# A change to a kernel

A Trainium2 kernel in Tile. Each change is traced through the code before it is run; then its result is given, and at the end why.

## The inputs

From the reference program:

~~~python
kernel_name = 'mk_adj_preln_d1_adj_512_d36d89'
def setup_inputs(seed: int = 0):
    np.random.seed(seed)
    _w = jnp.asarray
    def _rec_inputs():
        import jax
        import jax.numpy as jnp
        _gk = jax.random.key(seed)
        x = -0.0002928 + 1 * jax.random.normal(jax.random.fold_in(_gk, 1), (16, 1024, 512), jnp.float32)
        _w = (1.0 + jnp.arange(1024, dtype=jnp.float32)) ** -0.5
        _w = _w / _w.mean()
        _pij = jnp.clip(0.00390625 * _w[:, None] * _w[None, :], 0.0, 1.0)
        _a = jax.random.uniform(jax.random.fold_in(_gk, 2), (1024, 1024)) < _pij
        _a = jnp.logical_or(_a, jnp.eye(1024, dtype=bool))
        _af = _a.astype(jnp.float32)
        adj = _af
        return x, adj
    x, adj = _rec_inputs()
    def _L0_gnn_setup():
        import jax, jax.numpy as jnp
        import numpy as np
        B, N, D = (4, 2048, 512)
        H, HD = (8, 64)
        key = jax.random.key(seed)
        ks = jax.random.split(key, 6)
        x = jax.random.normal(ks[0], (B, N, D), dtype=jnp.float32)
        adj = (jax.random.uniform(ks[1], (N, N)) < 0.1).astype(jnp.float32)
        adj = jnp.maximum(adj, jnp.eye(N, dtype=jnp.float32))
        s = 0.02
        Wq = jax.random.normal(ks[2], (D, H * HD), dtype=jnp.float32) * s
        Wk = jax.random.normal(ks[3], (D, H * HD), dtype=jnp.float32) * s
        Wv = jax.random.normal(ks[4], (D, H * HD), dtype=jnp.float32) * s
        bq = jnp.zeros((H * HD,), dtype=jnp.float32)
        bk = jnp.zeros((H * HD,), dtype=jnp.float32)
        bv = jnp.zeros((H * HD,), dtype=jnp.float32)
        return {'x': x, 'adj': adj, 'Wq': Wq, 'bq': bq, 'Wk': Wk, 'bk': bk, 'Wv': Wv, 'bv': bv}
    _L0_gnn_all = _L0_gnn_setup()
    _L0_gnn_in = {k: v for k, v in _L0_gnn_all.items() if k in ('Wq', 'bq', 'Wk', 'bk', 'Wv', 'bv', )}
    del _L0_gnn_all
    return {
        "x": x,
        "adj": adj,
        "L0_gnn_Wq": _L0_gnn_in["Wq"],
        "L0_gnn_bq": _L0_gnn_in["bq"],
        "L0_gnn_Wk": _L0_gnn_in["Wk"],
        "L0_gnn_bk": _L0_gnn_in["bk"],
        "L0_gnn_Wv": _L0_gnn_in["Wv"],
        "L0_gnn_bv": _L0_gnn_in["bv"],
    }
~~~

## The kernel

This version passes the check below.

~~~python
from contextlib import ExitStack
import concourse.bass as bass
import concourse.tile as tile
from concourse import mybir
from concourse.bass import ts
from concourse.masks import make_identity
from concourse._compat import with_exitstack
F32 = mybir.dt.float32
I32 = mybir.dt.int32
AF = mybir.ActivationFunctionType
ALU = mybir.AluOpType
AX = mybir.AxisListType
P = 128
H = 8
HD = 64
EPS = 1e-5
BIG = 1e9
SUM_MAX = 2.0**40
SUM_MIN = 2.0**-30
CAPS = (11, 8, 6, 5, 4, 4, 3, 2)
PIECE = 5
PIECES = 17
LIST = CAPS[0] + PIECE * PIECES
UNITS = ((7, 0, 2), (6, 0, 3), (5, 0, 4), (4, 0, 4), (3, 0, 5), (2, 0, 6), (1, 0, 4), (1, 4, 4), (0, 0, 6), (-1, 0, 5), (0, 6, 5))
UMAX = max(n for _, _, n in UNITS)
SLOTS = sum(n for _, _, n in UNITS)
def main_path(tc, x, adj, Wq, bq, Wk, bk, Wv, bv, out, sums, cover):
    nc = tc.nc
    B, N, D = x.shape
    NT = N // P
    DC = D // P
    NU = len(UNITS)
    x_rows = x.rearrange("b n d -> (b n) d")
    out_rows = out.rearrange("b n d -> (b n) d")
    on = bass.IndirectOffsetOnAxis
    with ExitStack() as ctx:
        pool = lambda name, bufs=1, **k: ctx.enter_context(tc.tile_pool(name=name, bufs=bufs, **k))
        const = pool("const")
        xpool = pool("xpool", 14)
        hpool = pool("hpool", 2)
        htpool = pool("htpool", 12)
        kvpool = pool("kvpool", 3)
        gpool = pool("gpool", 3)
        work = pool("work", 2)
        small = pool("small", 4)
        wpool = pool("wpool", 3)
        dram = pool("dram", 3, space=bass.MemoryType.DRAM)
        psum = bass.MemoryType.PSUM
        ps_h = pool("ps_h", 1, space=psum)
        ps_kv = pool("ps_kv", 2, space=psum)
        ps_q = pool("ps_q", 2, space=psum)
        ps_a = pool("ps_a", 2, space=psum)
        ps_n = pool("ps_n", 1, space=psum)
        def adj_tile(name):
            return gpool.tile([P, 4, N], F32, tag="g", name=name)
        adj_a = [adj_tile(f"adj_{g}") for g in range(NT // 4)]
        for t in range(NT):
            nc.sync.dma_start(adj_a[t // 4][:, t % 4, :], adj[ts(t, P), :])
        ident = const.tile([P, P], F32, tag="ident", name="ident")
        make_identity(nc, ident)
        minus_half = const.tile([P, 1], F32, tag="mhalf", name="minus_half")
        nc.gpsimd.memset(minus_half, -0.5)
        rows = gpool.tile([P, 5, N], F32, tag="g", name="rows")
        iota, key_row, rank_row, from_end, junk = (rows[:, k, :] for k in range(5))
        nc.gpsimd.iota(iota, pattern=[[1, N]], base=0, channel_multiplier=0, allow_small_or_imprecise_dtypes=True)
        place = const.tile([P, NT], F32, tag="place", name="place")
        nc.gpsimd.iota(place, pattern=[[P, NT]], base=0, channel_multiplier=1, allow_small_or_imprecise_dtypes=True)
        below = const.tile([P, P], F32, tag="below", name="below")
        nc.vector.tensor_scalar(below, iota[:, :P], place[:, 0:1], None, op0=ALU.is_gt)
        W = {}
        bias = {}
        for name, w, vec in (("k", Wk, bk), ("v", Wv, bv), ("q", Wq, bq)):
            W[name] = const.tile([P, DC, H * HD], F32, tag="w" + name, name="w" + name)
            nc.sync.dma_start(W[name], w.rearrange("(c p) n -> p c n", p=P))
            bias[name] = const.tile([P, H * HD], F32, tag="b" + name, name=f"b{name}_rows")
            nc.sync.dma_start(bias[name], bass.AP(tensor=vec.tensor, offset=vec.offset, ap=[[0, P], [1, H * HD]]))
        degree = const.tile([P, NT], F32, tag="degree", name="degree")
        key = const.tile([P, NT], F32, tag="key", name="key")
        rank = const.tile([P, NT], F32, tag="rank", name="rank")
        perm_f = const.tile([P, NT], F32, tag="perm_f", name="perm_f")
        perm = const.tile([P, NT], I32, tag="perm", name="perm")
        for t in range(NT):
            nc.vector.tensor_scalar(
                junk, adj_a[t // 4][:, t % 4, :], 0.0, None, op0=ALU.not_equal, op1=ALU.add, accum_out=degree[:, t : t + 1]
            )
        nc.vector.scalar_tensor_tensor(key, degree, float(N), place, op0=ALU.mult, op1=ALU.subtract)
        def as_row(row, col, name):
            for half in range(2):
                pt = ps_q.tile([P, 4, P], F32, tag="q", name=f"p_{name}_{half}")
                for j in range(4):
                    t = 4 * half + j
                    nc.tensor.transpose(pt[:, j, :], col[:, t : t + 1].to_broadcast([P, P]), ident)
                nc.scalar.copy(row[:, ts(half, 512)], pt.rearrange("p j q -> p (j q)"))
        as_row(key_row, key, "key_row")
        for t in range(NT):
            nc.vector.tensor_scalar(
                junk, key_row, key[:, t : t + 1], None, op0=ALU.is_gt, op1=ALU.add, accum_out=rank[:, t : t + 1]
            )
        as_row(rank_row, rank, "rank_row")
        for t in range(NT):
            nc.vector.scalar_tensor_tensor(
                junk, rank_row, place[:, t : t + 1], iota, op0=ALU.is_equal, op1=ALU.mult, accum_out=perm_f[:, t : t + 1]
            )
            nc.vector.tensor_copy(perm[:, t : t + 1], perm_f[:, t : t + 1])
        X, HN, HT, KV, ST = {}, {}, {}, {}, {}
        def tile_at(n):
            return n // NT, NT - 1 - n % NT
        def nth(b, t):
            return b * NT + NT - 1 - t
        def load_x(n):
            b, t = tile_at(n)
            X[n] = xpool.tile([P, D], F32, tag="x", name=f"x_{b}_{t}")
            nc.gpsimd.indirect_dma_start(
                out=X[n][:], out_offset=None, in_=x_rows, in_offset=on(ap=perm[:, t : t + 1], axis=0), element_offset=b * N * D
            )
        def stats(n):
            b, t = tile_at(n)
            st = small.tile([P, nc.vector.BN_STATS_DIM], F32, tag="st", name=f"st_{b}_{t}")
            mv = small.tile([P, nc.vector.BN_AGGR_DIM], F32, tag="mv", name=f"mv_{b}_{t}")
            rstd = small.tile([P, 1], F32, tag="rstd", name=f"rstd_{b}_{t}")
            nc.vector.bn_stats(st, X[n])
            nc.vector.bn_aggr(mv, st)
            nc.vector.tensor_scalar_add(rstd, mv[:, 1:2], EPS)
            nc.gpsimd.tensor_tensor(rstd, rstd, minus_half, ALU.pow)
            ST[n] = mv, rstd
        def norm(n):
            b, t = tile_at(n)
            mv, rstd = ST.pop(n)
            shift = small.tile([P, 1], F32, tag="shift", name=f"shift_{b}_{t}")
            nc.vector.scalar_tensor_tensor(shift, mv[:, 0:1], -1.0, rstd, op0=ALU.mult, op1=ALU.mult)
            HN[n] = hpool.tile([P, D], F32, tag="h", name=f"h_{b}_{t}")
            nc.scalar.activation(HN[n], X[n], AF.Relu, bias=shift, scale=rstd)
        def flip(n):
            b, t = tile_at(n)
            hn = HN.pop(n)
            pt = ps_h.tile([P, DC, P], F32, tag="pht", name=f"pht_{b}_{t}")
            for c in range(DC):
                nc.tensor.transpose(pt[:, c, :], hn[:, ts(c, P)], ident)
            HT[n] = htpool.tile([P, DC, P], F32, tag="hT", name=f"hT_{b}_{t}")
            nc.scalar.copy(HT[n], pt)
        def project(pt, name, n):
            for c in range(DC):
                nc.tensor.matmul(pt, HT[n][:, c, :], W[name][:, c, :], start=(c == 0), stop=(c == DC - 1))
        def proj_kv(n):
            b, t = tile_at(n)
            if b not in KV:
                KV[b] = dram.tile([N, 2 * D], F32, tag="kv", name=f"kv_{b}")
            kv = kvpool.tile([P, 2, D], F32, tag="kvt", name=f"kvt_{b}_{t}")
            for j, name in enumerate("kv"):
                pt = ps_kv.tile([P, D], F32, tag="pkv", name=f"p{name}_{b}_{t}")
                project(pt, name, n)
                nc.vector.tensor_tensor(kv[:, j, :], pt, bias[name], ALU.add)
            nc.sync.dma_start(KV[b][ts(t, P), :], kv.rearrange("p j d -> p (j d)"))
        spot = const.tile([P, SLOTS], F32, tag="spot", name="spot")
        index = const.tile([P, SLOTS], I32, tag="index", name="index")
        mask = const.tile([P, SLOTS], F32, tag="mask", name="mask")
        first_col = {}
        col = 0
        for tile_, first, count in UNITS:
            first_col[tile_, first] = col
            col += count
        owner = const.tile([P, P], F32, tag="owner", name="owner")
        owner_t = const.tile([P, P], F32, tag="owner_t", name="owner_t")
        def spread(t, found):
            for tile_, first, count in UNITS:
                if tile_ == t:
                    c = first_col[t, first]
                    nc.vector.tensor_copy(spot[:, c : c + count], found[:, first : first + count])
        def make_lists():
            nc.vector.tensor_scalar(from_end, rank_row, -1.0, float(N), op0=ALU.mult, op1=ALU.add)
            adj_p = [adj_tile(f"adj_sorted_{g}") for g in range(NT // 4)]
            for t in range(NT):
                row = adj_p[t // 4][:, t % 4, :]
                nc.gpsimd.indirect_dma_start(out=row, out_offset=None, in_=adj, in_offset=on(ap=perm[:, t : t + 1], axis=0))
                nc.vector.scalar_tensor_tensor(row, row, 0.0, from_end, op0=ALU.not_equal, op1=ALU.mult)
                if t:
                    found = small.tile([P, 8], F32, tag="found", name=f"found_{t}")
                    nc.vector.max(found, row)
                    spread(t, found)
            row = adj_p[0][:, 0, :]
            found = const.tile([P, LIST + 1], F32, tag="found0", name="found_0")
            for k in range(LIST // 8):
                nc.vector.max(found[:, ts(k, 8)], row)
                if k < LIST // 8 - 1:
                    nc.vector.match_replace(row, found[:, ts(k, 8)], row, 0.0)
            spread(0, found)
            rest = found[:, CAPS[0] : LIST]
            flag = small.tile([P, PIECES], F32, tag="flag", name="flag")
            count = small.tile([P, 1], F32, tag="count", name="count")
            nc.vector.tensor_scalar(
                flag, rest.rearrange("p (c k) -> p c k", k=PIECE)[:, :, 0], 0.0, None, op0=ALU.is_gt, op1=ALU.add, accum_out=count
            )
            before = ps_n.tile([P, 1], F32, tag="n", name="p_before")
            nc.tensor.matmul(before, below, count, start=True, stop=True)
            begin = found[:, LIST : LIST + 1]
            nc.vector.tensor_copy(begin, before)
            end = small.tile([P, 1], F32, tag="end", name="end")
            nc.vector.tensor_tensor(end, begin, count, ALU.add)
            nc.vector.tensor_scalar(owner, iota[:, :P], end, None, op0=ALU.is_lt)
            nc.vector.scalar_tensor_tensor(owner, iota[:, :P], begin, owner, op0=ALU.is_ge, op1=ALU.mult)
            p_ot = ps_h.tile([P, P], F32, tag="pht", name="p_owner_t")
            nc.tensor.transpose(p_ot, owner, ident)
            nc.scalar.copy(owner_t, p_ot)
            width = LIST + 1 - CAPS[0]
            p_list = ps_n.tile([P, width], F32, tag="n", name="p_list")
            nc.tensor.matmul(p_list, owner, found[:, CAPS[0] : LIST + 1], start=True, stop=True)
            part = small.tile([P, 1], F32, tag="part", name="part")
            nc.vector.tensor_tensor(part, place[:, 0:1], p_list[:, width - 1 : width], ALU.subtract)
            pick = small.tile([P, PIECES], F32, tag="pick", name="pick")
            nc.vector.tensor_scalar(pick, iota[:, :PIECES], part, None, op0=ALU.is_equal)
            picked = small.tile([P, PIECES, PIECE], F32, tag="picked", name="picked")
            nc.vector.tensor_tensor(
                picked,
                p_list[:, : PIECES * PIECE].rearrange("p (c k) -> p c k", k=PIECE),
                pick[:, :, None].to_broadcast([P, PIECES, PIECE]),
                ALU.mult,
            )
            c = first_col[-1, 0]
            nc.vector.tensor_reduce(spot[:, c : c + PIECE], picked.rearrange("p c k -> p k c"), AX.X, ALU.add)
            at = small.tile([P, SLOTS], F32, tag="at", name="at")
            nc.vector.tensor_scalar(at, spot, -1.0, float(N), op0=ALU.mult, op1=ALU.add)
            nc.vector.tensor_scalar(index, at, float(N - 1), None, op0=ALU.min)
            nc.vector.tensor_scalar(mask, spot, 0.0, -BIG * HD**0.5, op0=ALU.is_equal, op1=ALU.mult)
            used = small.tile([P, SLOTS], F32, tag="used", name="used")
            nc.vector.tensor_scalar(used, spot, 0.0, None, op0=ALU.is_gt, op1=ALU.add, accum_out=cover[:, 0:1])
            nc.vector.tensor_reduce(cover[:, 1:2], degree, AX.X, ALU.add)
        Q, G, WT, ACC = {}, {}, {}, {}
        def queries(b, t):
            pt = ps_q.tile([P, D], F32, tag="q", name=f"pq_{b}_{t}")
            if t >= 0:
                project(pt, "q", nth(b, t))
                HT.pop(nth(b, t))
            else:
                nc.tensor.matmul(pt, owner, Q[b, 0], start=True, stop=True)
                Q[b, t] = pt
                return
            if t == 0:
                q = Q[b, t] = work.tile([P, D], F32, tag="q0", name=f"q0_{b}")
            else:
                q = Q[b, t] = pt
            nc.vector.tensor_tensor(q, pt, bias["q"], ALU.add)
        def gather(i):
            b, u = divmod(i, NU)
            t, first, count = UNITS[u]
            c = first_col[t, first]
            G[i] = gpool.tile([P, UMAX, 2, D], F32, tag="g", name=f"g_{b}_{u}")
            for s in range(count):
                nc.gpsimd.indirect_dma_start(
                    out=G[i][:, s].rearrange("p j d -> p (j d)"),
                    out_offset=None,
                    in_=KV[b][:],
                    in_offset=on(ap=index[:, c + s : c + s + 1], axis=0),
                )
        def score(i):
            b, u = divmod(i, NU)
            t, first, count = UNITS[u]
            c = first_col[t, first]
            k = G[i][:, :count, 0, :]
            nc.vector.tensor_tensor(k, k, Q[b, t][:, None, :].to_broadcast([P, count, D]), ALU.mult)
            if first == 0:
                WT[b, t] = wpool.tile([P, CAPS[t] if t >= 0 else PIECE, H], F32, tag="w" if t else "w0", name=f"w_{b}_{t}")
            w = WT[b, t][:, first : first + count, :]
            nc.vector.tensor_reduce(w, k.rearrange("p s (h d) -> p s h d", h=H), AX.X, ALU.add)
            nc.vector.tensor_tensor(w, w, mask[:, c : c + count, None].to_broadcast([P, count, H]), ALU.add)
            nc.scalar.activation(w, w, AF.Exp, scale=HD**-0.5)
        ON_ACT = ()
        def weigh(i):
            b, u = divmod(i, NU)
            t, first, count = UNITS[u]
            v = G[i][:, :count, 1, :].rearrange("p s (h d) -> p s h d", h=H)
            w = WT[b, t][:, first : first + count, :]
            if u in ON_ACT:
                for s in range(count):
                    for h in range(H):
                        nc.scalar.mul(v[:, s, h, :], v[:, s, h, :], w[:, s, h : h + 1])
            else:
                nc.vector.tensor_tensor(v, v, w[:, :, :, None].to_broadcast([P, count, H, HD]), ALU.mult)
        BY_REDUCE = (9,)
        def add_up(i):
            b, u = divmod(i, NU)
            t, first, count = UNITS[u]
            v = G.pop(i)[:, :count, 1, :]
            home = max(t, 0)
            units = [k for k, (t_, _, _) in enumerate(UNITS) if max(t_, 0) == home]
            if u == units[0]:
                ACC[b, home] = ps_a.tile([P, D], F32, tag="acc", name=f"acc_{b}_{home}")
            acc = ACC[b, home]
            if u in BY_REDUCE:
                r = work.tile([P, D], F32, tag="r", name=f"r_{b}_{u}")
                nc.vector.tensor_reduce(r, v.rearrange("p s d -> p d s"), AX.X, ALU.add)
                terms = [r]
            else:
                terms = [v[:, s, :] for s in range(count)]
            for k, term in enumerate(terms):
                nc.tensor.matmul(
                    acc,
                    owner_t if t < 0 else ident,
                    term,
                    start=(u == units[0] and k == 0),
                    stop=(u == units[-1] and k == len(terms) - 1),
                )
        def finish(b, t):
            s = sums[:, b * NT + t, :]
            nc.vector.tensor_reduce(s, WT.pop((b, t)).rearrange("p s h -> p h s"), AX.X, ALU.add)
            if t == 0:
                more = small.tile([P, H], F32, tag="more", name=f"more_{b}")
                nc.vector.tensor_reduce(more, WT.pop((b, -1)).rearrange("p s h -> p h s"), AX.X, ALU.add)
                pt = ps_n.tile([P, H], F32, tag="n", name=f"p_more_{b}")
                nc.tensor.matmul(pt, owner_t, more, start=True, stop=True)
                nc.vector.tensor_tensor(s, s, pt, ALU.add)
            nc.vector.tensor_scalar(s, s, 2.0**-60, None, op0=ALU.max)
            inv = small.tile([P, H], F32, tag="inv", name=f"inv_{b}_{t}")
            nc.vector.reciprocal(inv, s)
            o = work.tile([P, D], F32, tag="o", name=f"o_{b}_{t}")
            nc.vector.tensor_mul(
                o.rearrange("p (h d) -> p h d", h=H),
                ACC.pop((b, t)).rearrange("p (h d) -> p h d", h=H),
                inv[:, :, None].to_broadcast([P, H, HD]),
            )
            nc.gpsimd.tensor_tensor(o, o, X.pop(nth(b, t)), ALU.add)
            nc.gpsimd.indirect_dma_start(
                out=out_rows, out_offset=on(ap=perm[:, t : t + 1], axis=0), in_=o[:], in_offset=None, element_offset=b * N * D
            )
        tiles = B * NT
        done = [0]
        def ahead(n):
            if n + 3 < tiles:
                load_x(n + 3)
            if n + 2 < tiles:
                stats(n + 2)
            if n + 1 < tiles:
                flip(n + 1)
            proj_kv(n)
            if n + 2 < tiles:
                norm(n + 2)
        def go_ahead(target):
            while done[0] < min(tiles, target):
                ahead(done[0])
                done[0] += 1
        for n in range(min(3, tiles)):
            load_x(n)
        for n in range(min(2, tiles)):
            stats(n)
            norm(n)
        flip(0)
        make_lists()
        LEAD = 2
        with tc.manual_schedule(engines={mybir.EngineType.PE, mybir.EngineType.DVE, mybir.EngineType.Activation, mybir.EngineType.Pool}):
            go_ahead(NT + LEAD)
            total = B * NU
            gather(0)
            gather(1)
            queries(0, UNITS[0][0])
            passed = 0
            for i in range(total):
                b, u = divmod(i, NU)
                if u == 0:
                    passed = 0
                passed += UNITS[u][2]
                score(i)
                if i:
                    weigh(i - 1)
                go_ahead(NT * (b + 1) + LEAD + NT * passed // SLOTS)
                if i + 1 < total:
                    nb, nu = divmod(i + 1, NU)
                    nt = UNITS[nu][0]
                    if (nb, nt) not in Q:
                        queries(nb, nt)
                if i:
                    add_up(i - 1)
                if i + 2 < total:
                    gather(i + 2)
                if i:
                    pb, pu = divmod(i - 1, NU)
                    home = max(UNITS[pu][0], 0)
                    if pu == NU - 1 or max(UNITS[pu + 1][0], 0) != home:
                        finish(pb, home)
            weigh(total - 1)
            add_up(total - 1)
            finish(B - 1, 0)
def general_path(tc, x, adj, Wq, bq, Wk, bk, Wv, bv, out):
    nc = tc.nc
    B, N, D = x.shape
    NT, NH, DC = N // P, N // 512, D // P
    TH = NT // NH
    with ExitStack() as ctx:
        pool = lambda name, bufs=1, **k: ctx.enter_context(tc.tile_pool(name=name, bufs=bufs, **k))
        const = pool("g_const")
        one = pool("g_one")
        work = pool("g_work", 2)
        ps = pool("g_ps", 2, space=bass.MemoryType.PSUM)
        ident = const.tile([P, P], F32, tag="ident", name="g_ident")
        make_identity(nc, ident)
        minus_half = const.tile([P, 1], F32, tag="mhalf", name="g_minus_half")
        nc.gpsimd.memset(minus_half, -0.5)
        W, bias = {}, {}
        for name, w, vec in (("k", Wk, bk), ("q", Wq, bq), ("v", Wv, bv)):
            W[name] = const.tile([P, DC, H * HD], F32, tag="w" + name, name="g_w" + name)
            nc.sync.dma_start(W[name], w.rearrange("(c p) n -> p c n", p=P))
            if name == "v":
                bias[name] = const.tile([P, H * HD], F32, tag="bv", name="g_bv_rows")
                src = bass.AP(tensor=vec.tensor, offset=vec.offset, ap=[[0, P], [1, H * HD]])
            else:
                bias[name] = const.tile([P, DC], F32, tag="b" + name, name=f"g_b{name}_cols")
                src = vec.rearrange("(c p) -> p c", p=P)
            nc.sync.dma_start(bias[name], src)
        mask = const.tile([P, NT, N], F32, tag="mask", name="g_mask")
        for t in range(NT):
            nc.sync.dma_start(mask[:, t, :], adj[ts(t, P), :])
            nc.vector.tensor_scalar(mask[:, t, :], mask[:, t, :], 0.0, BIG, op0=ALU.is_equal, op1=ALU.mult)
        with tc.For_i(0, B, 1) as b:
            X = one.tile([P, NT, D], F32, tag="x", name="g_x")
            nc.sync.dma_start(X, x[bass.ds(b, 1), :, :].rearrange("o (t p) d -> p (o t) d", p=P))
            HT = one.tile([P, DC, N], F32, tag="hT", name="g_hT")
            for t in range(NT):
                st = work.tile([P, nc.vector.BN_STATS_DIM], F32, tag="st", name=f"g_st_{t}")
                mv = work.tile([P, nc.vector.BN_AGGR_DIM], F32, tag="mv", name=f"g_mv_{t}")
                rstd = work.tile([P, 1], F32, tag="rstd", name=f"g_rstd_{t}")
                nc.vector.bn_stats(st, X[:, t, :])
                nc.vector.bn_aggr(mv, st)
                nc.vector.tensor_scalar_add(rstd, mv[:, 1:2], EPS)
                nc.gpsimd.tensor_tensor(rstd, rstd, minus_half, ALU.pow)
                hn = work.tile([P, D], F32, tag="hn", name=f"g_hn_{t}")
                nc.vector.tensor_scalar(hn, X[:, t, :], mv[:, 0:1], rstd, op0=ALU.subtract, op1=ALU.mult)
                pt = ps.tile([P, DC, P], F32, tag="a", name=f"g_pht_{t}")
                for c in range(DC):
                    nc.tensor.transpose(pt[:, c, :], hn[:, ts(c, P)], ident)
                nc.scalar.activation(HT[:, :, ts(t, P)], pt, AF.Relu)
            QT = one.tile([P, DC, N], F32, tag="qT", name="g_qT")
            KT = one.tile([P, DC, N], F32, tag="kT", name="g_kT")
            V = one.tile([P, NT, H * HD], F32, tag="v", name="g_v")
            for name, dst in (("q", QT), ("k", KT)):
                for p in range(DC):
                    for hf in range(NH):
                        acc = ps.tile([P, 512], F32, tag="a", name=f"g_p{name}_{p}_{hf}")
                        for c in range(DC):
                            nc.tensor.matmul(acc, W[name][:, c, ts(p, P)], HT[:, c, ts(hf, 512)], start=(c == 0), stop=(c == DC - 1))
                        d, bcol = dst[:, p, ts(hf, 512)], bias[name][:, p : p + 1]
                        if name == "q":
                            nc.vector.tensor_scalar(d, acc, bcol, -(HD**-0.5), op0=ALU.add, op1=ALU.mult)
                        else:
                            nc.scalar.activation(d, acc, AF.Identity, bias=bcol)
            for t in range(NT):
                acc = ps.tile([P, 512], F32, tag="a", name=f"g_pv_{t}")
                for c in range(DC):
                    nc.tensor.matmul(acc, HT[:, c, ts(t, P)], W["v"][:, c, :], start=(c == 0), stop=(c == DC - 1))
                nc.vector.tensor_add(V[:, t, :], acc, bias["v"])
            for it in range(NT):
                inv = work.tile([P, H], F32, tag="sum", name=f"g_sum_{it}")
                o = work.tile([P, D], F32, tag="o", name=f"g_o_{it}")
                for h in range(H):
                    p, rows = h // 2, slice((h % 2) * HD, (h % 2) * HD + HD)
                    sc = ps.tile([P, NH, 512], F32, tag="s", name=f"g_s_{it}_{h}", bufs=1)
                    for hf in range(NH):
                        nc.tensor.matmul(sc[:, hf, :], QT[rows, p, ts(it, P)], KT[rows, p, ts(hf, 512)], start=True, stop=True)
                    s = work.tile([P, N], F32, tag="S", name=f"g_S_{it}_{h}")
                    nmax = work.tile([P, 1], F32, tag="nmax", name=f"g_nmax_{it}_{h}")
                    nc.vector.tensor_tensor_reduce(
                        s, sc.rearrange("p a b -> p (a b)"), mask[:, it, :], 1.0, 3.0e38, ALU.add, ALU.min, nmax
                    )
                    nc.scalar.activation(s, s, AF.Exp, bias=nmax, scale=-1.0, accum_out=inv[:, h : h + 1])
                    pt = work.tile([P, NT, P], F32, tag="PT", name=f"g_PT_{it}_{h}")
                    for g in range(NT // 4):
                        pp = ps.tile([P, 4, P], F32, tag="a", name=f"g_pt_{it}_{h}_{g}")
                        for j in range(4):
                            nc.tensor.transpose(pp[:, j, :], s[:, ts(4 * g + j, P)], ident)
                        nc.vector.tensor_copy(pt[:, 4 * g : 4 * g + 4, :], pp)
                    po = ps.tile([P, HD], F32, tag="o", name=f"g_po_{it}_{h}")
                    for t in range(NT):
                        nc.tensor.matmul(po, pt[:, t, :], V[:, t, ts(h, HD)], start=(t == 0), stop=(t == NT - 1))
                    nc.vector.tensor_copy(o[:, ts(h, HD)], po)
                nc.vector.reciprocal(inv, inv)
                nc.vector.tensor_mul(
                    o.rearrange("p (h d) -> p h d", h=H),
                    o.rearrange("p (h d) -> p h d", h=H),
                    inv[:, :, None].to_broadcast([P, H, HD]),
                )
                nc.vector.tensor_add(o, o, X[:, it, :])
                nc.sync.dma_start(out[bass.ds(b, 1), ts(it, P), :].rearrange("o p d -> p (o d)"), o)
def all_rows_fine(tc, pool, sums, cover, count):
    nc = tc.nc
    flat = sums.rearrange("p i s -> p (i s)")
    both = pool.tile([P, 4], F32, tag="c_both", name="c_both")
    nc.vector.tensor_reduce(both[:, 0:1], flat, AX.X, ALU.add)
    nc.vector.tensor_reduce(both[:, 1:2], flat, AX.X, ALU.min)
    nc.vector.tensor_scalar(both[:, 0:1], both[:, 0:1], SUM_MAX, None, op0=ALU.is_lt)
    nc.vector.tensor_scalar(both[:, 1:2], both[:, 1:2], SUM_MIN, None, op0=ALU.is_gt)
    nc.vector.tensor_copy(both[:, 2:4], cover)
    ones = pool.tile([P, 1], F32, tag="c_ones", name="c_ones")
    nc.gpsimd.memset(ones, 1.0)
    with tc.tile_pool(name="c_ps", bufs=1, space=bass.MemoryType.PSUM) as ps:
        n = ps.tile([1, 4], F32, tag="n", name="c_n")
        nc.tensor.matmul(n, ones, both, start=True, stop=True)
        got = pool.tile([1, 4], F32, tag="c_got", name="c_got")
        nc.vector.tensor_copy(got, n)
        nc.vector.tensor_tensor(got[:, 2:3], got[:, 2:3], got[:, 3:4], ALU.subtract)
        total = pool.tile([1, 1], F32, tag="c_total", name="c_total")
        nc.vector.tensor_reduce(total, got[:, 0:3], AX.X, ALU.add)
        nc.vector.tensor_scalar(count, total, 2.0 * P, None, op0=ALU.is_equal)
@with_exitstack
def gnn_attention_kernel(
    ctx: ExitStack,
    tc: tile.TileContext,
    x: bass.AP,
    adj: bass.AP,
    Wq: bass.AP,
    bq: bass.AP,
    Wk: bass.AP,
    bk: bass.AP,
    Wv: bass.AP,
    bv: bass.AP,
    out: bass.AP,
):
    B, N, D = x.shape
    keep = ctx.enter_context(tc.tile_pool(name="keep", bufs=1))
    sums = keep.tile([P, B * (N // P), H], F32, tag="sums", name="sums")
    cover = keep.tile([P, 2], F32, tag="cover", name="cover")
    main_path(tc, x, adj, Wq, bq, Wk, bk, Wv, bv, out, sums, cover)
    fine = keep.tile([1, 1], I32, tag="fine", name="fine")
    with tc.tile_pool(name="c_sb", bufs=1) as pool:
        all_rows_fine(tc, pool, sums, cover, fine)
    ok = tc.nc.values_load(fine, min_val=0, max_val=1)
    with tc.If(ok == 0):
        general_path(tc, x, adj, Wq, bq, Wk, bk, Wv, bv, out)
_INS = ["x", "adj", "L0_gnn_Wq", "L0_gnn_bq", "L0_gnn_Wk", "L0_gnn_bk", "L0_gnn_Wv", "L0_gnn_bv"]
_OUTS = [((16, 1024, 512), "float32")]
def kernel(**inputs):
    import numpy as _np
    import concourse.bacc as _bacc
    import concourse.tile as _tile
    from concourse import mybir as _mybir
    from concourse.bass_utils import run_bass_kernel_spmd as _run
    nc = _bacc.Bacc("TRN2", target_bir_lowering=False, num_devices=1)
    arrays, args = {}, []
    for name in _INS:
        a = _np.ascontiguousarray(inputs[name])
        arrays[f"in_{name}_dram"] = a
        args.append(nc.dram_tensor(f"in_{name}_dram", a.shape, _mybir.dt.from_np(a.dtype), kind="ExternalInput").ap())
    for i, (shape, dtype) in enumerate(_OUTS):
        dt = _mybir.dt.from_np(_np.dtype(dtype))
        args.append(nc.dram_tensor(f"out_{i}_dram", shape, dt, kind="ExternalOutput").ap())
    with _tile.TileContext(nc) as tc:
        gnn_attention_kernel(tc, *args)
    r = _run(nc, [arrays], core_ids=[0])
    got = tuple(r.results[0][f"out_{i}_dram"] for i in range(len(_OUTS)))
    return got[0]
~~~

## The check

Each version is built for the chip and then run in the instruction-level simulator with its race detector on. The run must end, and the outputs must be finite and agree with the reference within bounds. A version can fail by a data race, a semaphore race, a deadlock, NaN or inf, wrong values, a read of memory that it has not written, or a refusal by the build. The simulator fills memory that was never written with NaN and refuses most reads of bytes that still belong to an earlier tile. Tile gives a tile its slot at its first write; tiles of one tag take their slots in the order in which the code first writes them, while other ready work may be reordered; a deadlock over slots is found when the kernel is built.

## Change 1, to the kernel above

~~~diff
--- before.py
+++ after.py
@@ -17,13 +17,29 @@
 BIG = 1e9
 SUM_MAX = 2.0**40
 SUM_MIN = 2.0**-30
-CAPS = (11, 8, 6, 5, 4, 4, 3, 2)
-PIECE = 5
-PIECES = 17
+CAPS = (12, 8, 6, 5, 4, 4, 3, 2)
+PIECE = 4
+PIECES = 21
 LIST = CAPS[0] + PIECE * PIECES
-UNITS = ((7, 0, 2), (6, 0, 3), (5, 0, 4), (4, 0, 4), (3, 0, 5), (2, 0, 6), (1, 0, 4), (1, 4, 4), (0, 0, 6), (-1, 0, 5), (0, 6, 5))
+UNITS = (
+    (7, 0, 2),
+    (6, 0, 3),
+    (5, 0, 4),
+    (4, 0, 4),
+    (3, 0, 3),
+    (3, 3, 2),
+    (2, 0, 3),
+    (2, 3, 3),
+    (1, 0, 4),
+    (1, 4, 4),
+    (0, 0, 4),
+    (-1, 0, 4),
+    (0, 4, 4),
+    (0, 8, 4),
+)
 UMAX = max(n for _, _, n in UNITS)
 SLOTS = sum(n for _, _, n in UNITS)
+BY_VECTOR = (10, 11, 12)
 def main_path(tc, x, adj, Wq, bq, Wk, bk, Wv, bv, out, sums, cover):
     nc = tc.nc
     B, N, D = x.shape
@@ -36,21 +52,20 @@
     with ExitStack() as ctx:
         pool = lambda name, bufs=1, **k: ctx.enter_context(tc.tile_pool(name=name, bufs=bufs, **k))
         const = pool("const")
-        xpool = pool("xpool", 14)
+        xpool = pool("xpool", 16)
         hpool = pool("hpool", 2)
-        htpool = pool("htpool", 12)
+        htpool = pool("htpool", 13)
         kvpool = pool("kvpool", 3)
-        gpool = pool("gpool", 3)
+        gpool = pool("gpool", 5)
         work = pool("work", 2)
         small = pool("small", 4)
-        wpool = pool("wpool", 3)
         dram = pool("dram", 3, space=bass.MemoryType.DRAM)
         psum = bass.MemoryType.PSUM
         ps_h = pool("ps_h", 1, space=psum)
         ps_kv = pool("ps_kv", 2, space=psum)
         ps_q = pool("ps_q", 2, space=psum)
         ps_a = pool("ps_a", 2, space=psum)
-        ps_n = pool("ps_n", 1, space=psum)
+        ps_w = pool("ps_w", 1, space=psum)
         def adj_tile(name):
             return gpool.tile([P, 4, N], F32, tag="g", name=name)
         adj_a = [adj_tile(f"adj_{g}") for g in range(NT // 4)]
@@ -60,8 +75,9 @@
         make_identity(nc, ident)
         minus_half = const.tile([P, 1], F32, tag="mhalf", name="minus_half")
         nc.gpsimd.memset(minus_half, -0.5)
-        rows = gpool.tile([P, 5, N], F32, tag="g", name="rows")
-        iota, key_row, rank_row, from_end, junk = (rows[:, k, :] for k in range(5))
+        rows = gpool.tile([P, 4, N], F32, tag="g", name="rows")
+        iota, key_row, rank_row, from_end = (rows[:, k, :] for k in range(4))
+        junk = gpool.tile([P, N], F32, tag="g", name="junk")
         nc.gpsimd.iota(iota, pattern=[[1, N]], base=0, channel_multiplier=0, allow_small_or_imprecise_dtypes=True)
         place = const.tile([P, NT], F32, tag="place", name="place")
         nc.gpsimd.iota(place, pattern=[[P, NT]], base=0, channel_multiplier=1, allow_small_or_imprecise_dtypes=True)
@@ -141,22 +157,26 @@
         def project(pt, name, n):
             for c in range(DC):
                 nc.tensor.matmul(pt, HT[n][:, c, :], W[name][:, c, :], start=(c == 0), stop=(c == DC - 1))
-        def proj_kv(n):
+        KVT, PT = {}, {}
+        def proj_kv(n, j):
+            b, t = tile_at(n)
+            PT[n, j] = ps_kv.tile([P, D], F32, tag="pkv", name=f"p{'kv'[j]}_{b}_{t}")
+            project(PT[n, j], "kv"[j], n)
+        def store_kv(n, j):
             b, t = tile_at(n)
             if b not in KV:
                 KV[b] = dram.tile([N, 2 * D], F32, tag="kv", name=f"kv_{b}")
-            kv = kvpool.tile([P, 2, D], F32, tag="kvt", name=f"kvt_{b}_{t}")
-            for j, name in enumerate("kv"):
-                pt = ps_kv.tile([P, D], F32, tag="pkv", name=f"p{name}_{b}_{t}")
-                project(pt, name, n)
-                nc.vector.tensor_tensor(kv[:, j, :], pt, bias[name], ALU.add)
-            nc.sync.dma_start(KV[b][ts(t, P), :], kv.rearrange("p j d -> p (j d)"))
+            if j == 0:
+                KVT[n] = kvpool.tile([P, 2, D], F32, tag="kvt", name=f"kvt_{b}_{t}")
+            nc.vector.tensor_tensor(KVT[n][:, j, :], PT.pop((n, j)), bias["kv"[j]], ALU.add)
+            if j == 1:
+                nc.sync.dma_start(KV[b][ts(t, P), :], KVT.pop(n).rearrange("p j d -> p (j d)"))
         spot = const.tile([P, SLOTS], F32, tag="spot", name="spot")
         index = const.tile([P, SLOTS], I32, tag="index", name="index")
         mask = const.tile([P, SLOTS], F32, tag="mask", name="mask")
         first_col = {}
         col = 0
-        for tile_, first, count in UNITS:
+        for tile_, first, count in sorted(UNITS):
             first_col[tile_, first] = col
             col += count
         owner = const.tile([P, P], F32, tag="owner", name="owner")
@@ -166,23 +186,27 @@
                 if tile_ == t:
                     c = first_col[t, first]
                     nc.vector.tensor_copy(spot[:, c : c + count], found[:, first : first + count])
-        def make_lists():
-            nc.vector.tensor_scalar(from_end, rank_row, -1.0, float(N), op0=ALU.mult, op1=ALU.add)
-            adj_p = [adj_tile(f"adj_sorted_{g}") for g in range(NT // 4)]
-            for t in range(NT):
-                row = adj_p[t // 4][:, t % 4, :]
-                nc.gpsimd.indirect_dma_start(out=row, out_offset=None, in_=adj, in_offset=on(ap=perm[:, t : t + 1], axis=0))
-                nc.vector.scalar_tensor_tensor(row, row, 0.0, from_end, op0=ALU.not_equal, op1=ALU.mult)
-                if t:
-                    found = small.tile([P, 8], F32, tag="found", name=f"found_{t}")
-                    nc.vector.max(found, row)
-                    spread(t, found)
-            row = adj_p[0][:, 0, :]
-            found = const.tile([P, LIST + 1], F32, tag="found0", name="found_0")
-            for k in range(LIST // 8):
-                nc.vector.max(found[:, ts(k, 8)], row)
-                if k < LIST // 8 - 1:
-                    nc.vector.match_replace(row, found[:, ts(k, 8)], row, 0.0)
+        ADJ = {}
+        found0 = const.tile([P, LIST + 1], F32, tag="found0", name="found_0")
+        def sorted_rows(t):
+            if t % 4 == 0:
+                ADJ[t // 4] = adj_tile(f"adj_sorted_{t // 4}")
+            row = ADJ[t // 4][:, t % 4, :]
+            nc.gpsimd.indirect_dma_start(out=row, out_offset=None, in_=adj, in_offset=on(ap=perm[:, t : t + 1], axis=0))
+        def list_of(t):
+            row = ADJ[t // 4][:, t % 4, :]
+            nc.vector.scalar_tensor_tensor(row, row, 0.0, from_end, op0=ALU.not_equal, op1=ALU.mult)
+            if t:
+                found = small.tile([P, 8], F32, tag="found", name=f"found_{t}")
+                nc.vector.max(found, row)
+                spread(t, found)
+        def longest(k):
+            row = ADJ[0][:, 0, :]
+            nc.vector.max(found0[:, ts(k, 8)], row)
+            if k < LIST // 8 - 1:
+                nc.vector.match_replace(row, found0[:, ts(k, 8)], row, 0.0)
+        def pieces():
+            found = found0
             spread(0, found)
             rest = found[:, CAPS[0] : LIST]
             flag = small.tile([P, PIECES], F32, tag="flag", name="flag")
@@ -190,7 +214,7 @@
             nc.vector.tensor_scalar(
                 flag, rest.rearrange("p (c k) -> p c k", k=PIECE)[:, :, 0], 0.0, None, op0=ALU.is_gt, op1=ALU.add, accum_out=count
             )
-            before = ps_n.tile([P, 1], F32, tag="n", name="p_before")
+            before = ps_h.tile([P, 1], F32, tag="pht", name="p_before")
             nc.tensor.matmul(before, below, count, start=True, stop=True)
             begin = found[:, LIST : LIST + 1]
             nc.vector.tensor_copy(begin, before)
@@ -202,7 +226,7 @@
             nc.tensor.transpose(p_ot, owner, ident)
             nc.scalar.copy(owner_t, p_ot)
             width = LIST + 1 - CAPS[0]
-            p_list = ps_n.tile([P, width], F32, tag="n", name="p_list")
+            p_list = ps_h.tile([P, width], F32, tag="pht", name="p_list")
             nc.tensor.matmul(p_list, owner, found[:, CAPS[0] : LIST + 1], start=True, stop=True)
             part = small.tile([P, 1], F32, tag="part", name="part")
             nc.vector.tensor_tensor(part, place[:, 0:1], p_list[:, width - 1 : width], ALU.subtract)
@@ -224,26 +248,34 @@
             used = small.tile([P, SLOTS], F32, tag="used", name="used")
             nc.vector.tensor_scalar(used, spot, 0.0, None, op0=ALU.is_gt, op1=ALU.add, accum_out=cover[:, 0:1])
             nc.vector.tensor_reduce(cover[:, 1:2], degree, AX.X, ALU.add)
-        Q, G, WT, ACC = {}, {}, {}, {}
+        Q, PQ, G, ACC = {}, {}, {}, {}
+        scores = ps_w.tile([P, SLOTS, H], F32, tag="w", name="scores")
+        weights = const.tile([P, SLOTS, H], F32, tag="weights", name="weights")
+        tiles = B * NT
+        total = B * NU
+        def unit(i):
+            b, u = divmod(i, NU)
+            t, first, count = UNITS[u]
+            c = first_col[t, first]
+            return b, t, slice(c, c + count), c, count
+        def heads(v):
+            return v.rearrange("p s (h d) -> p s h d", h=H)
         def queries(b, t):
-            pt = ps_q.tile([P, D], F32, tag="q", name=f"pq_{b}_{t}")
+            pt = PQ[b, t] = ps_q.tile([P, D], F32, tag="q", name=f"pq_{b}_{t}")
             if t >= 0:
                 project(pt, "q", nth(b, t))
                 HT.pop(nth(b, t))
             else:
                 nc.tensor.matmul(pt, owner, Q[b, 0], start=True, stop=True)
-                Q[b, t] = pt
-                return
+        def add_bias(b, t):
+            pt = Q[b, t] = PQ.pop((b, t))
             if t == 0:
-                q = Q[b, t] = work.tile([P, D], F32, tag="q0", name=f"q0_{b}")
-            else:
-                q = Q[b, t] = pt
-            nc.vector.tensor_tensor(q, pt, bias["q"], ALU.add)
+                Q[b, t] = work.tile([P, D], F32, tag="q0", name=f"q0_{b}")
+            if t >= 0:
+                nc.vector.tensor_tensor(Q[b, t], pt, bias["q"], ALU.add)
         def gather(i):
-            b, u = divmod(i, NU)
-            t, first, count = UNITS[u]
-            c = first_col[t, first]
-            G[i] = gpool.tile([P, UMAX, 2, D], F32, tag="g", name=f"g_{b}_{u}")
+            b, t, w, c, count = unit(i)
+            G[i] = gpool.tile([P, UMAX, 2, D], F32, tag="g", name=f"g_{b}_{i % NU}")
             for s in range(count):
                 nc.gpsimd.indirect_dma_start(
                     out=G[i][:, s].rearrange("p j d -> p (j d)"),
@@ -251,61 +283,56 @@
                     in_=KV[b][:],
                     in_offset=on(ap=index[:, c + s : c + s + 1], axis=0),
                 )
-        def score(i):
-            b, u = divmod(i, NU)
-            t, first, count = UNITS[u]
-            c = first_col[t, first]
+        def multiply(i):
+            b, t, w, c, count = unit(i)
             k = G[i][:, :count, 0, :]
             nc.vector.tensor_tensor(k, k, Q[b, t][:, None, :].to_broadcast([P, count, D]), ALU.mult)
-            if first == 0:
-                WT[b, t] = wpool.tile([P, CAPS[t] if t >= 0 else PIECE, H], F32, tag="w" if t else "w0", name=f"w_{b}_{t}")
-            w = WT[b, t][:, first : first + count, :]
-            nc.vector.tensor_reduce(w, k.rearrange("p s (h d) -> p s h d", h=H), AX.X, ALU.add)
-            nc.vector.tensor_tensor(w, w, mask[:, c : c + count, None].to_broadcast([P, count, H]), ALU.add)
-            nc.scalar.activation(w, w, AF.Exp, scale=HD**-0.5)
-        ON_ACT = ()
-        def weigh(i):
-            b, u = divmod(i, NU)
-            t, first, count = UNITS[u]
-            v = G[i][:, :count, 1, :].rearrange("p s (h d) -> p s h d", h=H)
-            w = WT[b, t][:, first : first + count, :]
-            if u in ON_ACT:
+        def score(i):
+            b, t, w, c, count = unit(i)
+            sc = scores[:, w, :]
+            nc.vector.tensor_reduce(sc, heads(G[i][:, :count, 0, :]), AX.X, ALU.add)
+            nc.vector.tensor_tensor(sc, sc, mask[:, w, None].to_broadcast([P, count, H]), ALU.add)
+            nc.scalar.activation(weights[:, w, :], sc, AF.Exp, scale=HD**-0.5)
+            if i % NU in BY_VECTOR:
+                nc.scalar.activation(sc, sc, AF.Exp, scale=HD**-0.5)
+            else:
+                v = heads(G[i][:, :count, 1, :])
                 for s in range(count):
                     for h in range(H):
-                        nc.scalar.mul(v[:, s, h, :], v[:, s, h, :], w[:, s, h : h + 1])
-            else:
-                nc.vector.tensor_tensor(v, v, w[:, :, :, None].to_broadcast([P, count, H, HD]), ALU.mult)
-        BY_REDUCE = (9,)
+                        nc.scalar.activation(v[:, s, h, :], v[:, s, h, :], AF.Identity, scale=weights[:, c + s, h : h + 1])
+        def weigh(i):
+            b, t, w, c, count = unit(i)
+            v = G[i][:, :count, 1, :]
+            if i % NU in BY_VECTOR:
+                nc.vector.tensor_tensor(heads(v), heads(v), scores[:, w, :, None].to_broadcast([P, count, H, HD]), ALU.mult)
+            if count == 4 and b < B - 1:
+                nc.vector.tensor_tensor(v[:, 0:2], v[:, 0:2], v[:, 2:4], ALU.add)
         def add_up(i):
-            b, u = divmod(i, NU)
-            t, first, count = UNITS[u]
+            b, t, w, c, count = unit(i)
+            u = i % NU
             v = G.pop(i)[:, :count, 1, :]
             home = max(t, 0)
             units = [k for k, (t_, _, _) in enumerate(UNITS) if max(t_, 0) == home]
             if u == units[0]:
                 ACC[b, home] = ps_a.tile([P, D], F32, tag="acc", name=f"acc_{b}_{home}")
-            acc = ACC[b, home]
-            if u in BY_REDUCE:
-                r = work.tile([P, D], F32, tag="r", name=f"r_{b}_{u}")
-                nc.vector.tensor_reduce(r, v.rearrange("p s d -> p d s"), AX.X, ALU.add)
-                terms = [r]
-            else:
-                terms = [v[:, s, :] for s in range(count)]
-            for k, term in enumerate(terms):
+            count = 2 if count == 4 and b < B - 1 else count
+            for s in range(count):
                 nc.tensor.matmul(
-                    acc,
+                    ACC[b, home],
                     owner_t if t < 0 else ident,
-                    term,
-                    start=(u == units[0] and k == 0),
-                    stop=(u == units[-1] and k == len(terms) - 1),
+                    v[:, s, :],
+                    start=(u == units[0] and s == 0),
+                    stop=(u == units[-1] and s == count - 1),
                 )
         def finish(b, t):
             s = sums[:, b * NT + t, :]
-            nc.vector.tensor_reduce(s, WT.pop((b, t)).rearrange("p s h -> p h s"), AX.X, ALU.add)
+            c = first_col[t, 0]
+            nc.vector.tensor_reduce(s, weights[:, c : c + CAPS[t], :].rearrange("p s h -> p h s"), AX.X, ALU.add)
             if t == 0:
                 more = small.tile([P, H], F32, tag="more", name=f"more_{b}")
-                nc.vector.tensor_reduce(more, WT.pop((b, -1)).rearrange("p s h -> p h s"), AX.X, ALU.add)
-                pt = ps_n.tile([P, H], F32, tag="n", name=f"p_more_{b}")
+                c = first_col[-1, 0]
+                nc.vector.tensor_reduce(more, weights[:, c : c + PIECE, :].rearrange("p s h -> p h s"), AX.X, ALU.add)
+                pt = ps_h.tile([P, H], F32, tag="pht", name=f"p_more_{b}")
                 nc.tensor.matmul(pt, owner_t, more, start=True, stop=True)
                 nc.vector.tensor_tensor(s, s, pt, ALU.add)
             nc.vector.tensor_scalar(s, s, 2.0**-60, None, op0=ALU.max)
@@ -321,62 +348,98 @@
             nc.gpsimd.indirect_dma_start(
                 out=out_rows, out_offset=on(ap=perm[:, t : t + 1], axis=0), in_=o[:], in_offset=None, element_offset=b * N * D
             )
-        tiles = B * NT
-        done = [0]
-        def ahead(n):
-            if n + 3 < tiles:
-                load_x(n + 3)
-            if n + 2 < tiles:
-                stats(n + 2)
-            if n + 1 < tiles:
-                flip(n + 1)
-            proj_kv(n)
-            if n + 2 < tiles:
-                norm(n + 2)
-        def go_ahead(target):
-            while done[0] < min(tiles, target):
-                ahead(done[0])
-                done[0] += 1
+        HALVES = (0, 1, 1, 1, 1, 0, 1, 1, 2, 1, 2, 2, 2, 1)
+        HALVES_0 = (1, 1, 2, 2, 2, 1, 2, 2, 2, 1, 2, 2, 2, 1)
+        def pending(h):
+            n, j = divmod(h, 2)
+            before, after = [], []
+            if j == 0:
+                if n + 2 < tiles:
+                    before.append((stats, n + 2))
+                if n + 1 < tiles:
+                    before.append((flip, n + 1))
+            else:
+                if n + 3 < tiles:
+                    before.append((load_x, n + 3))
+                if n + 2 < tiles:
+                    after.append((norm, n + 2))
+            return before, after
+        def run(calls):
+            for f, *args in calls:
+                f(*args)
         for n in range(min(3, tiles)):
             load_x(n)
-        for n in range(min(2, tiles)):
-            stats(n)
-            norm(n)
-        flip(0)
-        make_lists()
-        LEAD = 2
         with tc.manual_schedule(engines={mybir.EngineType.PE, mybir.EngineType.DVE, mybir.EngineType.Activation, mybir.EngineType.Pool}):
-            go_ahead(NT + LEAD)
-            total = B * NU
-            gather(0)
-            gather(1)
+            nc.vector.tensor_scalar(from_end, rank_row, -1.0, float(N), op0=ALU.mult, op1=ALU.add)
+            for n in range(min(2, tiles)):
+                stats(n)
+                norm(n)
+            for t in range(NT):
+                sorted_rows(t)
+            flip(0)
+            lists = [(list_of, t) for t in range(NT)] + [(longest, k) for k in range(LIST // 8)]
+            for h in range(2 * NT):
+                before, after = pending(h)
+                run(before)
+                proj_kv(*divmod(h, 2))
+                run(lists[: 2 if h % 2 else 1])
+                lists = lists[2 if h % 2 else 1 :]
+                store_kv(*divmod(h, 2))
+                run(after)
+            run(lists)
+            pieces()
+            for i in range(3):
+                gather(i)
             queries(0, UNITS[0][0])
-            passed = 0
+            add_bias(0, UNITS[0][0])
+            half = 2 * NT
+            ended = None
             for i in range(total):
                 b, u = divmod(i, NU)
-                if u == 0:
-                    passed = 0
-                passed += UNITS[u][2]
-                score(i)
+                nb, nu = divmod(i + 1, NU)
+                new_tile = i + 1 < total and (nb, UNITS[nu][0]) not in Q
+                last = min(2 * tiles, half + (HALVES if b else HALVES_0)[u])
+                todo = list(range(half, last))
+                half = last
+                if i + 3 < total:
+                    gather(i + 3)
                 if i:
                     weigh(i - 1)
-                go_ahead(NT * (b + 1) + LEAD + NT * passed // SLOTS)
-                if i + 1 < total:
-                    nb, nu = divmod(i + 1, NU)
-                    nt = UNITS[nu][0]
-                    if (nb, nt) not in Q:
-                        queries(nb, nt)
+                k = 0
+                for k, h in enumerate(todo):
+                    before, after = pending(h)
+                    run(before)
+                    proj_kv(*divmod(h, 2))
+                    if k == 0:
+                        multiply(i)
+                    elif k == 1:
+                        score(i)
+                    store_kv(*divmod(h, 2))
+                    run(after)
+                if len(todo) < 1:
+                    multiply(i)
+                if new_tile and UNITS[nu][0] >= 0:
+                    queries(nb, UNITS[nu][0])
                 if i:
                     add_up(i - 1)
-                if i + 2 < total:
-                    gather(i + 2)
+                if len(todo) < 2:
+                    score(i)
+                if new_tile:
+                    if UNITS[nu][0] < 0:
+                        queries(nb, UNITS[nu][0])
+                    add_bias(nb, UNITS[nu][0])
+                if ended:
+                    finish(*ended)
+                    ended = None
                 if i:
                     pb, pu = divmod(i - 1, NU)
                     home = max(UNITS[pu][0], 0)
                     if pu == NU - 1 or max(UNITS[pu + 1][0], 0) != home:
-                        finish(pb, home)
+                        ended = pb, home
             weigh(total - 1)
             add_up(total - 1)
+            if ended:
+                finish(*ended)
             finish(B - 1, 0)
 def general_path(tc, x, adj, Wq, bq, Wk, bk, Wv, bv, out):
     nc = tc.nc
~~~

### Trace

1. Hunks in order.
 - Constants: `CAPS[0]` 12, `PIECE` 4, `PIECES` 21, 14 units, `UMAX` 4, new `BY_VECTOR`.
 - Pools: `xpool` 16, `htpool` 13, `gpool` 5; `wpool` and `ps_n` go, `ps_w` arrives.
 - `rows` loses one plane; `junk` is its own tile under tag "g".
 - `proj_kv` splits into `proj_kv`/`store_kv` through `PT`, `KVT`.
 - `first_col` follows `sorted(UNITS)`.
 - `make_lists` splits into `sorted_rows`, `list_of`, `longest`, `pieces`; small matmuls move to tag "pht".
 - `scores` in PSUM and `weights` in SBUF replace `WT`.
 - `queries`/`add_bias` split through `PQ`; `multiply` leaves `score`; `weigh` and `add_up` fold pairs.
 - The schedule becomes half steps with `HALVES` and `HALVES_0`.

2. Constants. LIST = 12 + 84 = 96, so `LIST // 8` = 12 groups fill columns 0..95 and `begin` is column 96. `rest` is 84 = 21×4. Unit counts sum to 48. Sorted columns: (-1,0) at 0, (0,0) 4, (0,4) 8, (0,8) 12, (1,0) 16, (1,4) 20, (2,0) 24, (2,3) 27, (3,0) 30, (3,3) 33, (4,0) 35, (5,0) 39, (6,0) 43, (7,0) 46. Each tile's columns are contiguous and add to its cap, which `weights[:, c : c + CAPS[t], :]` needs. `p_list` has width 85, with begin at 84.

3. Could 21 pieces of 4 miss edges? The heaviest row has degree near 66, below 96. Rows above 12 give an estimated 105 to 110 pieces, under 128. If an edge were missed, `cover[:, 0:1]` would differ from the degree sum and `general_path` would overwrite the output, so this cannot produce wrong values.

4. SBUF bytes per partition. xpool 32768, hpool 4096, htpool 26624, kvpool 12288, gpool 5×16384 = 81920, work (q0, o) 8192: 165888. const: weights matrices 24576, bias rows 6144, four 512-byte squares 2048, spot/index/mask 576, `weights` 1536, found0 416, small columns about 224: 35520. small, padded to 32 bytes: 1248×4 = 4992. keep: about 4160. Total 210560, against about 212,800. It fits by about 2.3 KB.

5. PSUM: 1+2+2+2+1 = 8 banks. `scores` is 48×8×4 = 1536 bytes, within one bank. The Trainium skill's PSUM page requires 4-byte writes and at most one PSUM tensor input per VectorE instruction. `sc` is fp32; the mask add has `sc` and SBUF `mask`; `weigh` has SBUF `v` and `scores`; `multiply` has SBUF `k` and at most one PSUM operand, the query. No GpSimd instruction names `scores`. ACT and DVE meet in that bank, but all accesses belong to one Tile tensor, whose same-bank pairs on two engines are serialised.

6. Tag "g", five slots. adj_a 0 and 1, rows and junk take four; adj_sorted_0 takes the fifth; adj_sorted_1 takes adj_a 0, whose last reader is the degree loop before the block. `iota` lives until `pieces()` and `from_end` until `list_of(7)`, ahead of the three gathers. In the loop, `gather(i + 3)` at the top of i needs the slot of i-2, since i-1..i+2 are held. `add_up(i - 2)` ran at iteration i-1. It closes with exactly five slots.

7. List work: 8 + 12 = 20 calls; sixteen half steps take 1 and 2 alternately, up to 24, and `run(lists)` takes any rest. `list_of(0)` precedes every `longest(k)`, and all precede `pieces()`.

8. Half steps. HALVES_0 sums to 23, HALVES to 16. Batch 0 runs 16..38, batch 1 runs 39..54. Does every K/V store of the next batch come before its first gather? `gather` for (b+1,0) is at u=11. In batch 0, halves to 33 are done (32 needed meaning up to 31). In batch 1, up to 49, against 47. Batch 14 begins at 247 and reaches the cap 256 by u=10. All are stored first. For KV, batch b+3 starts near u=10 of b+1, long after the last gather from batch b.

9. Is htpool 13 a slot deadlock? `flip(n)` runs at half 2(n-1) and needs HT[n-13] queried. Batch 0: flip 13 at u5 needs HT[0], queried before the loop; 14 at u6 needs HT[1], u0; 17 at u10 needs HT[4], u3; 20 at u13 needs HT[7], u9. Batch 1: flip 21 at u2 needs HT[8], queried at (0,13); 22 at u4 needs HT[9], u0; 25 at u10 needs HT[12], u3; 28 at u13 needs HT[15], u9. Every release is earlier in the code.

10. xpool 16: `load_x(n + 3)` at half 2n+1 needs X[n-13] finished. Finishes fall at u2, 3, 4, 5, 7, 9, 11 and next batch's u1. Load 16 at (0,7) needs X[0], u2; load 20 at u11 needs X[4], u7; load 21 at u12 needs X[5], u9. Load 22 at (1,1) needs X[6], (0,11); load 23 at (1,3) needs X[7], finished (1,1); load 28 at u11 needs X[12], u7; load 29 at u12 needs X[13], u9. Closed.

11. PSUM rotation. `ps_q`: the query for t=0 at u9 reuses tile 2's slot, last read by `multiply(7)`; t=-1 at u10 reuses tile 1's, read by `multiply(9)`; next batch's tile 7 at u13 reuses t=0's, read by `add_bias`; tile 6 reuses -1's, read by `multiply(11)`. `ps_a`: tile 5's first `add_up` at i=3 needs tile 7's bank, whose `finish` ran at i=2. `ps_kv` is emptied by the matching `store_kv`. "pht" tiles are each consumed before the next is written, including `p_more`.

12. Names and data. With 0, 1 or 2 todo entries, `multiply(i)` then `score(i)` run exactly once each. `Q[b, 0]` is written by `add_bias` at u9 before the `owner` matmul at u10. For units 10, 11 and 12 the exponential is written both to `weights` and in place to `sc`, which `weigh` reads. Others scale V on ACT with `weights[:, c + s, h : h + 1]`, a [P,1] fp32 operand written just before; Tile orders that read after write.

13. Folding: `v[:, 0:2] += v[:, 2:4]` happens after both weighting forms, and `add_up` uses two terms under the same condition `count == 4 and b < B - 1`. The last batch keeps four. For t=-1 the sum commutes with `owner_t`. Start and stop land on the first and last unit's terms.

14. Single-buffered `weights`: columns of t=0 are read by `finish` at (b+1,1) and rewritten from (b+1,10). Tile 7's are read at u2. After the loop `ended` is None (u12 and u13 share home 0), and `finish(B - 1, 0)` closes the last tile; no finish is lost or doubled.

15. Weighing. No fault was found. The riskiest access is the gather into the fifth "g" slot, closed by `add_up(i - 1)` one iteration earlier; next is the tight SBUF total, with about 2.3 KB to spare. The forecast is a pass, the remaining doubt lying in space and in unseen padding.

Verdict before the run: it passes the check (chance of passing: 84 in 100).

### Result

The version passed the check. It also gave the right result on a Trainium2 chip.

## Why change 1 passed

A near version deadlocked:

~~~text
DeadlockException: Deadlock detected!
Tile x_2_1_1834 (needed by I-1837, InstDMACopy from kernel.py::129) is waiting for a slot of tag 'x' of pool 'xpool' (bufs=15); all of that tag's slots are held by x_0_0_485, x_1_0_1188, x_1_1_1046, x_1_2_944, x_1_3_841, x_1_4_760, x_1_5_606, x_1_6_569, x_1_7_527, x_2_2_1681, x_2_3_1615, x_2_4_1561, x_2_5_1453, x_2_6_1364, x_2_7_1267.
Tile pq_1_3_2012 (needed by I-2013, InstMatmult from kernel.py::159) is waiting for a slot of tag 'q' of pool 'ps_q' (bufs=2); all of that tag's slots are held by pq_1_4_1930, pq_1_5_1850.
If the tiles on a line above must be live at the same time, raise bufs= for their tag or give some of them another tag.
[cut]
~~~

From that version to this one:

~~~diff
--- before.py
+++ after.py
@@ -53,5 +53,5 @@
         pool = lambda name, bufs=1, **k: ctx.enter_context(tc.tile_pool(name=name, bufs=bufs, **k))
         const = pool("const")
-        xpool = pool("xpool", 15)
+        xpool = pool("xpool", 16)
         hpool = pool("hpool", 2)
         htpool = pool("htpool", 13)
~~~

The `xpool` rotation has no slot to spare. Under `tc.manual_schedule`, Pool keeps code order, and `load_x(n + 3)` runs at half `2n + 1`.

`HALVES_0` sums to 23, so batch 0 ends after half 38. Half 39 falls at (1,1) and loads tile 22, `x_2_1`. Tile 7, `x_0_0`, is released only by `finish(*ended)` in that same iteration, after the `todo` loop: `ended` was set at the end of (1,0).

With 15 slots, load 22 needs tile 7's slot. The load stands ahead of the Pool add that reads `X.pop(nth(b, t))`, so neither can proceed. The message agrees: `x_2_1` waits, and the 15 holders are `x_0_0`, `x_1_0` to `x_1_7` and `x_2_2` to `x_2_7`.

`xpool = pool("xpool", 16)` makes load 22 take the slot of tile 6, finished at (0,11). Load 23 follows at (1,3), after tile 7 is finished at (1,1).

The `pq_1_3` line is likely a consequence: at half 40, in (1,2), `stats(22)` reads the tile that was never loaded, and it stands ahead of `multiply` of (1,2) on DVE, the last reader of `pq_1_5`, so that query tile is not released. The cut part may say more.

The deciding rule, a slot is free only after its tile's last reader, comes from the message and the code's order.

The trace in hindsight. Step 10 decided it: it pairs load 22 at (1,1) with tile 6 and load 23 at (1,3) with tile 7, finished at (1,1). With one slot fewer, as in the near version, load 22 at (1,1) is paired with tile 7 instead, whose finish comes later in that same iteration.

The recount gives 210560 bytes against about 212,800, half sums of 23 and 16, and the same reuse points for `htpool`, `ps_q`, `ps_a` and tag "g".

Step 15 named the fifth "g" slot as riskiest, while the `x` tag had no slot to spare either. Step 3 rests on an estimated degree and piece count, backed by the `cover` test. The result settles the doubt about space and padding.

To carry over. When a manually ordered schedule moves loads and releases of one tag, find for each load the tile whose slot it takes, and check that tile's last reader is issued earlier, especially at the batch boundary where a delayed `finish` follows the load in the same iteration.
